# Start-up phase: placement of the decay and bias preparation, the keep-busy matmuls and the first fp16 copies

A Trainium2 kernel in Tile, reviewed for correctness before it was run.

## The reference

~~~python
import numpy as np
import jax
import jax.numpy as jnp
def _softmax(x, axis=-1):
    return jax.nn.softmax(x, axis=axis)
def _gelu(x):
    return jax.nn.gelu(x, approximate=True)
def _silu(x):
    return jax.nn.silu(x)
def _sigmoid(x):
    return jax.nn.sigmoid(x)
def _layernorm(x, axis=-1, eps=1e-05):
    m = jnp.mean(x, axis=axis, keepdims=True)
    v = jnp.var(x, axis=axis, keepdims=True)
    return (x - m) / jnp.sqrt(v + eps)
def _scatter_add(tgt, idx, src, axis=0):
    return tgt.at[idx].add(src)
def _segment_sum(src, seg, n):
    return jax.ops.segment_sum(src, seg, n)
kernel_name = 'mk_prb_d1_jaxref_r4_ecfbfb'
def setup_inputs(seed: int=0):
    np.random.seed(seed)
    _w = jnp.asarray
    def _L0_attn_setup():
        import jax, jax.numpy as jnp
        import numpy as np
        DIM = 512
        HIDDEN = 704
        EPS = 1e-05
        key = jax.random.key(seed)
        ks = jax.random.split(key, 8)
        B, T = (4, 512)
        x = jax.random.normal(ks[0], (B, T, DIM), dtype=jnp.float32)
        Wk = jax.random.normal(ks[1], (HIDDEN, DIM), dtype=jnp.float32) / np.sqrt(DIM)
        Wr = jax.random.normal(ks[2], (HIDDEN, DIM), dtype=jnp.float32) / np.sqrt(DIM)
        Wv = jax.random.normal(ks[3], (DIM, HIDDEN), dtype=jnp.float32) / np.sqrt(HIDDEN)
        time_mix_k = jnp.ones((DIM,), dtype=jnp.float32)
        time_mix_r = jnp.ones((DIM,), dtype=jnp.float32)
        time_decay = jax.random.uniform(ks[4], (HIDDEN,), dtype=jnp.float32, minval=-0.1, maxval=-0.01)
        ln_gamma = jnp.ones((DIM,), dtype=jnp.float32)
        ln_beta = jnp.zeros((DIM,), dtype=jnp.float32)
        return {'x': x, 'time_mix_k': time_mix_k, 'time_mix_r': time_mix_r, 'Wk': Wk, 'Wr': Wr, 'Wv': Wv, 'time_decay': time_decay, 'ln_gamma': ln_gamma, 'ln_beta': ln_beta}
    _L0_attn_in = _L0_attn_setup()
    def _L0_ffn_setup():
        import jax, jax.numpy as jnp
        import numpy as np
        key = jax.random.key(seed)
        k1, k2, k3, k4, k5 = jax.random.split(key, 5)
        B, L, H, N = (2, 512, 512, 2048)
        x = jax.random.normal(k1, (B, L, H), dtype=jnp.float32)
        W0 = jax.random.normal(k2, (N, H), dtype=jnp.float32) * (1.0 / np.sqrt(H))
        bias0 = jax.random.normal(k3, (N,), dtype=jnp.float32) * 0.02
        W1 = jax.random.normal(k4, (H, N), dtype=jnp.float32) * (1.0 / np.sqrt(N))
        bias1 = jax.random.normal(k5, (H,), dtype=jnp.float32) * 0.02
        return {'x': x, 'W0': W0, 'bias0': bias0, 'W1': W1, 'bias1': bias1}
    _L0_ffn_in = _L0_ffn_setup()
    _d = {'L0_attn_x': _L0_attn_in['x'], 'L0_attn_time_mix_k': _L0_attn_in['time_mix_k'], 'L0_attn_time_mix_r': _L0_attn_in['time_mix_r'], 'L0_attn_Wk': _L0_attn_in['Wk'], 'L0_attn_Wr': _L0_attn_in['Wr'], 'L0_attn_Wv': _L0_attn_in['Wv'], 'L0_attn_time_decay': _L0_attn_in['time_decay'], 'L0_attn_ln_gamma': _L0_attn_in['ln_gamma'], 'L0_attn_ln_beta': _L0_attn_in['ln_beta'], 'L0_ffn_W0': _L0_ffn_in['W0'], 'L0_ffn_bias0': _L0_ffn_in['bias0'], 'L0_ffn_W1': _L0_ffn_in['W1'], 'L0_ffn_bias1': _L0_ffn_in['bias1']}
    _x0 = _d['L0_attn_x']
    _d['L0_attn_x'] = jax.random.normal(jax.random.fold_in(jax.random.key(seed), 1), (4, 1024, 512), dtype=_x0.dtype)
    del _x0
    return _d
def reference(L0_attn_x, L0_attn_time_mix_k, L0_attn_time_mix_r, L0_attn_Wk, L0_attn_Wr, L0_attn_Wv, L0_attn_time_decay, L0_attn_ln_gamma, L0_attn_ln_beta, L0_ffn_W0, L0_ffn_bias0, L0_ffn_W1, L0_ffn_bias1):
    def _L0_attn_ref(x, time_mix_k, time_mix_r, Wk, Wr, Wv, time_decay, ln_gamma, ln_beta):
        import jax, jax.numpy as jnp
        import numpy as np
        DIM = 512
        HIDDEN = 704
        EPS = 1e-05
        xx = jnp.concatenate([x[:, 1:2, :], x[:, :-1, :]], axis=1) - x
        k = jnp.einsum('btc,hc->bth', x + xx * time_mix_k, Wk)
        r = jnp.einsum('btc,hc->bth', x + xx * time_mix_r, Wr)
        w = jnp.exp(-jnp.exp(time_decay))
        def step(state, kr):
            k_t, r_t = kr
            state = state * w + jax.nn.relu(k_t)
            return (state, state * r_t)
        B = x.shape[0]
        init = jnp.zeros((B, HIDDEN), dtype=x.dtype)
        _, out = jax.lax.scan(step, init, (jnp.swapaxes(k, 0, 1), jnp.swapaxes(r, 0, 1)))
        out = jnp.swapaxes(out, 0, 1)
        out = jnp.einsum('bth,ch->btc', out, Wv)
        mu = jnp.mean(out, axis=-1, keepdims=True)
        var = jnp.var(out, axis=-1, keepdims=True)
        out = (out - mu) * jax.lax.rsqrt(var + EPS) * ln_gamma + ln_beta
        return out
    def _L0_ffn_ref(x, W0, bias0, W1, bias1):
        import jax, jax.numpy as jnp
        import numpy as np
        B, L, H = x.shape
        X = x.reshape(-1, H).astype(jnp.float16)
        D = jnp.dot(X.astype(jnp.float32), W0.T) + bias0
        D = jax.nn.gelu(D, approximate=False).astype(jnp.float16)
        E = jnp.dot(D.astype(jnp.float32), W1.T) + bias1
        return E.astype(jnp.float16).reshape(B, L, H)
    x = L0_attn_x
    xn = _layernorm(x, axis=-1)
    x = x + _L0_attn_ref(xn, L0_attn_time_mix_k, L0_attn_time_mix_r, L0_attn_Wk, L0_attn_Wr, L0_attn_Wv, L0_attn_time_decay, L0_attn_ln_gamma, L0_attn_ln_beta) + _L0_ffn_ref(xn, L0_ffn_W0, L0_ffn_bias0, L0_ffn_W1, L0_ffn_bias1)
    return x
~~~

## The kernel before

This version passed the check below.

~~~python
from collections import defaultdict
from contextlib import ExitStack
from functools import partial
import concourse.bass as bass
import concourse.tile as tile
from concourse import mybir
from concourse.masks import make_identity
from concourse._compat import with_exitstack
F16 = mybir.dt.float16
F32 = mybir.dt.float32
F32R = mybir.dt.float32r
I32 = mybir.dt.int32
AF = mybir.ActivationFunctionType
ALU = mybir.AluOpType
P = 128
EPS = 1e-5
@with_exitstack
def time_mix_and_gelu_ffn(
    ctx: ExitStack,
    tc: tile.TileContext,
    x: bass.AP,
    mix_k: bass.AP,
    mix_r: bass.AP,
    wkT: bass.AP,
    wrT: bass.AP,
    wvT: bass.AP,
    decay: bass.AP,
    gamma: bass.AP,
    beta: bass.AP,
    w0T: bass.AP,
    bias0: bass.AP,
    w1T: bass.AP,
    bias1: bass.AP,
    out: bass.AP,
):
    nc = tc.nc
    B, T, C = x.shape
    HID = wkT.shape[1]
    N = w0T.shape[1]
    TB = 512
    NS = TB // P
    NC = C // P
    NN = N // P
    Q = 32
    QS = 62
    RAW_OUT = 2
    S = 4096.0
    MASK = -4096
    NF = HID // P
    H0 = NF * P
    HF = P // 2
    assert HID - H0 == HF and TB == C
    blocks = [(b, t) for b in range(B) for t in range(0, T, TB)]
    LAST = len(blocks) - 1
    def pool(name, bufs, **kw):
        return ctx.enter_context(tc.tile_pool(name=name, bufs=bufs, **kw))
    wide = pool("wide", 1)
    const = pool("const", 1)
    ps_mm = pool("ps_mm", 4, space=bass.MemoryType.PSUM)
    ps_e = pool("ps_e", 4, space=bass.MemoryType.PSUM)
    dram = pool("dram", 1, space=bass.MemoryType.DRAM)
    def part(name, dtype=F32R, tag="q", bufs=QS):
        return wide.tile([P, TB], dtype, tag=tag, name=name, bufs=bufs)
    def temp(name):
        return const.tile([P, TB], F32, tag="s", name=name, bufs=6)
    def small(shape, tag, name, bufs=2):
        return const.tile(shape, F32, tag=tag, name=name, bufs=bufs)
    def bank(name):
        return ps_mm.tile([P, TB], F32, tag="mm", name=name)
    def tokens_of(i, s):
        b, t0 = blocks[i]
        return b, slice(t0 + s * P, t0 + (s + 1) * P)
    def load_x(i, name, amid=()):
        xs = const.tile([P, NS, C], F32, tag="x", name=f"{name}_{i}")
        for s in range(NS):
            for load in amid[s : s + 1]:
                load()
            b, rows = tokens_of(i, s)
            nc.sync.dma_start(xs[:, s, :], x[b, rows, :])
        return xs
    FIRST = 3
    sources = (wkT, wrT)
    raw_w = {}
    def load_raw(kind, h):
        w = part(f"w{'kr'[kind]}_{h}", F32)
        raw_w[kind, h] = w.rearrange("p (c k) -> p c k", c=NC)
        src = sources[kind].rearrange("(c p) k -> p c k", p=P)
        nc.sync.dma_start(raw_w[kind, h], src[:, :, h * P : (h + 1) * P])
    ident = part("ident", F32)[:, :P]
    make_identity(nc, ident)
    nhalf = const.tile([P, NS], F32, name="nhalf")
    nc.vector.memset(nhalf, -0.5)
    eps_sb = const.tile([P, 1], F32, name="eps_sb")
    nc.vector.memset(eps_sb, EPS)
    mix_rows = part("mix_rows", F32)[: 2 * NC, :P]
    mix_sb = const.tile([P, 2 * NC], F32, name="mix_sb")
    rest_sb = const.tile([P, 2 * NC], F32, name="rest_sb")
    mk_sb, mr_sb = mix_sb[:, :NC], mix_sb[:, NC:]
    ND = NF + 1
    late_rows = part("late_rows", F32)[: ND + NN, :P]
    nc.gpsimd.memset(late_rows[:, HF:], 0.0)
    late_sb = const.tile([P, ND + NN], F32, name="late_sb")
    w_sb, b0_sb = late_sb[:, :ND], late_sb[:, ND:]
    def rows_of(ap):
        return ap.rearrange("(c p) -> c p", p=P)
    def load_late_rows():
        nc.sync.dma_start(late_rows[:NF], rows_of(decay[:H0]))
        nc.sync.dma_start(
            late_rows[NF:ND, :HF], decay[H0:].rearrange("(c p) -> c p", p=HF)
        )
        nc.sync.dma_start(late_rows[ND:], rows_of(bias0))
    with tc.manual_schedule(engines={nc.sync.engine, nc.scalar.engine}):
        nc.scalar.dma_start(mix_rows[:NC], rows_of(mix_k))
        nc.scalar.dma_start(mix_rows[NC:], rows_of(mix_r))
        x_now = load_x(
            0,
            "x",
            (
                lambda: None,
                lambda: None,
                lambda: [load_raw(0, h) for h in range(FIRST)],
                load_late_rows,
            ),
        )
        for h in range(FIRST):
            load_raw(1, h)
    raw_half = part("raw_half", F32).rearrange("p (two c k) -> p two c k", two=2, c=NC)
    gamma_sb = const.tile([P, C], F32, name="gamma_sb")
    beta_sb = const.tile([P, C], F32, name="beta_sb")
    b1_sb = const.tile([P, C], F32, name="b1_sb")
    wv_raw, wv = {}, {}
    def load_late_constants():
        for h in range(NF + 1):
            wv_raw[h] = part(f"wvraw_{h}", F32)
        for h in range(NF):
            nc.sync.dma_start(wv_raw[h], wvT[h * P : (h + 1) * P, :])
        for half in range(2):
            nc.sync.dma_start(wv_raw[NF][half * HF : (half + 1) * HF], wvT[H0:, :])
        nc.sync.dma_start(gamma_sb, gamma.partition_broadcast(P))
        nc.sync.dma_start(beta_sb, beta.partition_broadcast(P))
        nc.sync.dma_start(b1_sb, bias1.partition_broadcast(P))
    def split(hi, lo, raw):
        nc.scalar.copy(hi, raw)
        nc.vector.tensor_sub(lo, raw, hi.bitcast(F32))
    G = TB // P
    w0h, w0l, w0ls = {}, {}, {}
    w0l_dram = [dram.tile([P, G, NC, P], F32R, name=f"w0d_{g}") for g in range(NN // G)]
    w0_raw = {}
    def load_w0(g, c, **home):
        w0_raw[c, g] = raw = part(f"w0raw_{g}_{c}", F32, **home)
        nc.sync.dma_start(raw, w0T[c * P : (c + 1) * P, g * TB : (g + 1) * TB])
    def split_w0(g, c):
        w0h[c, g], w0l[c, g] = part(f"w0h_{c}_{g}"), part(f"w0l_{c}_{g}")
        split(w0h[c, g], w0l[c, g], w0_raw.pop((c, g)))
    def store_w0l(g):
        for c in range(NC):
            terms = w0l[c, g].rearrange("p (n k) -> p n k", k=P)
            stores.append((w0l_dram[g][:, :, c, :].bitcast(F32), terms.bitcast(F32)))
    def load_w0l(i, n):
        if i > 1:
            w0ls[i, n] = part(f"w0l_{i}_{n}", tag="w0l", bufs=3)
            g, k = divmod(n, G)
            src = w0l_dram[g][:, k].rearrange("p c k -> p (c k)")
            nc.sync.dma_start(w0ls[i, n].bitcast(F32), src.bitcast(F32))
    w1_dram = [dram.tile([P, 2, C], F32R, name=f"w1d_{n}") for n in range(NN)]
    w1_raw = {}
    stores = []
    def store_weights():
        while stores:
            nc.sync.dma_start(*stores.pop(0))
    def load_w1_raw(n):
        w1_raw[n] = part(f"w1raw_{n}", F32)
        nc.sync.dma_start(w1_raw[n], w1T[n * P : (n + 1) * P, :])
    def load_w1(i, n):
        if i == LAST and n >= NN - 2:
            parts = [part(f"w1_{i}_{n}_{p}") for p in range(2)]
            for p in range(2):
                nc.sync.dma_start(parts[p].bitcast(F32), w1_dram[n][:, p, :].bitcast(F32))
            return parts
        w1 = wide.tile([P, 2, C], F32R, tag="w1", name=f"w1_{i}_{n}", bufs=2)
        if i == 0:
            split(w1[:, 0, :], w1[:, 1, :], w1_raw.pop(n))
            stores.append((w1_dram[n].bitcast(F32), w1.bitcast(F32)))
        else:
            nc.sync.dma_start(w1.bitcast(F32), w1_dram[n].bitcast(F32))
        return [w1[:, p, :] for p in range(2)]
    kr_dram = {
        (kind, h): [dram.tile([P, TB], F32R, name=f"krd_{kind}_{h}_{p}") for p in range(3)]
        for kind in range(2)
        for h in range(NF)
    }
    half_w = [part(f"half_w_{kind}", tag="half", bufs=2) for kind in range(2)]
    half_w = [w.rearrange("p (c two k) -> p c two k", c=NC, two=2) for w in half_w]
    def truncated(raw, name):
        u = temp(name)
        nc.vector.tensor_scalar(u.bitcast(I32), raw.bitcast(I32), MASK, None, ALU.bitwise_and)
        return u
    def split_kr(block, kind, h):
        raw = raw_w.pop((kind, h)).rearrange("p c k -> p (c k)")
        name = f"{kind}_{h}"
        u = truncated(raw, f"wu_{name}")
        d = temp(f"wd_{name}")
        nc.vector.tensor_sub(d, raw, u)
        terms = [part(f"wt_{name}_{p}", tag="kr", bufs=6) for p in range(3)]
        nc.scalar.copy(terms[0], u)
        nc.scalar.activation(terms[1], d, AF.Copy, scale=S)
        nc.vector.scalar_tensor_tensor(terms[2], d, -S, u, ALU.mult, ALU.add)
        for p in range(3):
            stores.append((kr_dram[kind, h][p].bitcast(F32), terms[p].bitcast(F32)))
        return [t.rearrange("p (c k) -> p c k", c=NC) for t in terms]
    def split_half():
        u = truncated(raw_half.rearrange("p two c k -> p (two c k)"), "half_u")
        u = u.rearrange("p (two c k) -> p two c k", two=2, c=NC)
        for kind in range(2):
            nc.scalar.copy(half_w[kind][:, :, 0, :], u[:, kind])
            nc.vector.tensor_sub(half_w[kind][:, :, 1, :], raw_half[:, kind], u[:, kind])
    def split_wv(h):
        raw = wv_raw[h]
        u = truncated(raw, f"vu_{h}")
        d = temp(f"vd_{h}")
        nc.vector.tensor_sub(d, raw, u)
        if h < NF:
            wv[h] = [part(f"wv_{h}_{p}") for p in range(3)]
            nc.scalar.copy(wv[h][0], u)
            nc.scalar.activation(wv[h][1], d, AF.Copy, scale=S)
            nc.vector.scalar_tensor_tensor(wv[h][2], d, -S, u, ALU.mult, ALU.add)
        else:
            wv[h] = [part(f"wv_{h}_{p}") for p in range(2)]
            for p, (top, low) in enumerate(((u, d), (d, u))):
                nc.scalar.activation(wv[h][p][:HF], top[:HF], AF.Copy, scale=-S)
                nc.scalar.activation(wv[h][p][HF:], low[HF:], AF.Copy, scale=-S)
    def load_kr(j, kind, h):
        terms = [part(f"kr_{j}_{kind}_{h}_{p}", tag="kr", bufs=6) for p in range(3)]
        for p in range(3):
            nc.sync.dma_start(terms[p].bitcast(F32), kr_dram[kind, h][p].bitcast(F32))
        return [t.rearrange("p (c k) -> p c k", c=NC) for t in terms]
    def split_x(raw, name):
        u = truncated(raw, f"u{name}")
        h, l, m = (part(f"{p}{name}") for p in "hlm")
        nc.scalar.copy(h, u)
        yield
        nc.vector.tensor_sub(l, raw, u)
        yield
        nc.vector.scalar_tensor_tensor(m, l.bitcast(F32), -S, u, ALU.mult, ALU.add)
        return h, l, m
    xnT = const.tile([P, NC, TB + 1], F32, name="xnT")
    last = const.tile([P, NC, 1], F32, name="last")
    carry = const.tile([P, NF + 1], F32, name="carry")
    def rstd_of(var, name):
        n = var.shape[1]
        r = small([P, n], f"rstd{n}", name)
        nc.gpsimd.tensor_scalar_add(r, var, EPS)
        nc.gpsimd.tensor_tensor(r, r, nhalf[:, :n], ALU.pow)
        return r
    def stats_of(mv, s, src, name):
        st6 = small([P, 6], "st6", name)
        nc.vector.bn_stats(st6, src)
        nc.vector.bn_aggr(mv[:, s, :], st6)
    def normalize(dst, src, mean, rstd):
        nc.vector.tensor_scalar(dst, src, mean, rstd, ALU.subtract, ALU.mult)
    norm = {}
    def norm_stats(i, xs, *ss):
        if 0 in ss:
            norm[i] = small([P, NS, 2], "mv", f"mvx_{i}")
        for s in ss:
            stats_of(norm[i], s, xs[:, s, :], f"stx_{i}_{s}")
        if NS - 1 in ss:
            norm[i] = norm[i], rstd_of(norm[i][:, :, 1], f"rx_{i}")
    def norm_apply(i, xs):
        mv, rstd = norm.pop(i)
        for s in range(NS):
            normalize(xs[:, s, :], xs[:, s, :], mv[:, s, 0:1], rstd[:, s : s + 1])
    def transposed(xn, first=0, end=(P // Q) ** 2):
        src = xn.rearrange("p s (c i a) -> p s c i a", c=NC, a=Q)
        dst = xnT[:, :, 1:].rearrange("p c (s j b) -> p s c j b", s=NS, b=Q)
        for k in range(first, end):
            j, i = divmod(k, P // Q)
            nc.vector.transpose(
                dst[i * Q : (i + 1) * Q, :, :, j, :],
                src[j * Q : (j + 1) * Q, :, :, i, :],
            )
    x16s, xks, xrs = {}, {}, {}
    def half_tile(name):
        return const.tile([P, TB], F16, tag="h16", name=name, bufs=NS)
    def x16(i, c):
        x16s[i, c] = half_tile(f"x16_{i}_{c}")
        nc.scalar.copy(x16s[i, c], xnT[:, c, 1:])
    parts_now = {}
    def scaled_now(i, c):
        parts_now[i, c] = [temp(f"x{k}_{i}_{c}") for k in "kr"]
        for kind, dst in enumerate(parts_now[i, c]):
            j = kind * NC + c
            nc.scalar.activation(
                dst, xnT[:, c, 1:], AF.Identity, scale=rest_sb[:, j : j + 1]
            )
    def mixed(i, c):
        t0 = blocks[i][1]
        prior, now = xnT[:, c, :TB], xnT[:, c, 1:]
        if t0 > 0:
            nc.gpsimd.tensor_copy(xnT[:, c, 0:1], last[:, c, :])
        else:
            nc.vector.tensor_copy(xnT[:, c, 0:1], now[:, 0:2][:, 1:2])
        if t0 + TB < T:
            nc.gpsimd.tensor_copy(last[:, c, :], xnT[:, c, TB : TB + 1])
        xk, xr = parts_now.pop((i, c))
        nc.vector.scalar_tensor_tensor(
            xk, prior, mk_sb[:, c : c + 1], xk, ALU.mult, ALU.add
        )
        yield
        nc.vector.scalar_tensor_tensor(
            prior, prior, mr_sb[:, c : c + 1], xr, ALU.mult, ALU.add
        )
        xks[i, c], xrs[i, c] = xk, prior
    def split_xk(i, c):
        xks[i, c] = yield from split_x(xks[i, c], f"k_{i}_{c}")
    def split_xr(i, c):
        xrs[i, c] = yield from split_x(xrs[i, c], f"r_{i}_{c}")
    def ffn_input(i):
        xf = [part(f"xf_{i}_{c}", tag="xf", bufs=4) for c in range(NC)]
        for c in range(NC):
            nc.scalar.copy(xf[c], x16s.pop((i, c)))
        return xf
    def product(dst, w, src, c):
        return nc.tensor.matmul(dst, w[:, c, :], src, start=(c == 0), stop=(c == NC - 1))
    def first_inputs(xs, behind):
        pts = [ps_e.tile([P, TB], F32, tag="pe", name=f"pt_0_{c}") for c in range(NC)]
        idle = bank("idle")
        tiny = bank("small")
        mix_t, late_t = tiny[:, : 2 * NC], tiny[:, 2 * NC : 2 * NC + ND + NN]
        mv = small([P, NS, 2], "mv", "mvx_0")
        dev = small([P, NS], f"rstd{NS}", "rx_0")
        rstds = {}
        for c in range(NC):
            xks[0, c] = part(f"xk_0_{c}", F32)
            xrs[0, c] = part(f"xr_0_{c}", F32)
        zeros = nc.const_aps.tensor(0.0, (P, P), F32)
        def busy(n):
            for _ in range(n):
                nc.tensor.matmul(idle[:, :P], zeros, zeros, start=True, stop=True)
        def stats(s):
            stats_of(mv, s, xs[:, s, :], f"stx_0_{s}")
            rstds[s] = rstd_of(mv[:, s, 1:], f"rx_0_{s}")
        def first_stats():
            sixes = [small([P, 6], "st6", f"stx_0_{s}") for s in range(2)]
            rstds[0] = dev[:, :1]
            nc.vector.bn_stats(sixes[0], xs[:, 0, :])
            nc.vector.bn_aggr(mv[:, 0, :], sixes[0])
            nc.scalar.activation(rstds[0], mv[:, 0, 1:], AF.Sqrt, bias=eps_sb)
            nc.vector.bn_stats(sixes[1], xs[:, 1, :])
            nc.vector.reciprocal(rstds[0], rstds[0])
            normalized(0, slice(0, P))
            normalized(0, slice(P, C))
            nc.vector.bn_aggr(mv[:, 1, :], sixes[1])
            rstds[1] = rstd_of(mv[:, 1, 1:], "rx_0_1")
        def normalized(s, cols=slice(0, C)):
            normalize(xs[:, s, cols], xs[:, s, cols], mv[:, s, 0:1], rstds[s])
        def turned(s):
            for c in range(NC):
                nc.tensor.transpose(
                    pts[c][:, s * P : (s + 1) * P], xs[:, s, c * P : (c + 1) * P], ident
                )
        def mixed_first(kind, c, a, b):
            src = pts[c]
            dst = (xks, xrs)[kind][0, c]
            scaled_x = dst if kind == 0 else temp(f"ar_0_{c}")
            j = kind * NC + c
            m = mix_sb[:, j : j + 1]
            scaled = nc.scalar.activation(
                scaled_x[:, a:b], src[:, a:b], AF.Identity, scale=rest_sb[:, j : j + 1]
            )
            def add(a, b, before):
                return nc.vector.scalar_tensor_tensor(
                    dst[:, a:b], src[:, before], m, scaled_x[:, a:b], ALU.mult, ALU.add
                )
            if a == 0:
                add(0, 1, slice(1, 2))
                a = 1
            return scaled, add(a, b, slice(a - 1, b - 1))
        def products(c, cols):
            for h, pk in enumerate(pks):
                product(pk[:, cols], raw_w[0, h], xks[0, c][:, cols], c)
        with tc.manual_schedule(
            engines={nc.scalar.engine, nc.vector.engine, nc.tensor.engine}
        ):
            nc.scalar.activation(dev[:, 1:2], eps_sb, AF.Sqrt)
            busy(10)
            nc.tensor.transpose(mix_t, mix_rows, ident[: 2 * NC, : 2 * NC])
            first_stats()
            nc.scalar.copy(mix_sb, mix_t)
            nc.scalar.activation(rest_sb, mix_t, AF.Identity, bias=1.0, scale=-1.0)
            turned(0)
            busy(1)
            pks = [bank(f"pk_0_{h}") for h in range(FIRST)]
            groups = [(0,), (1,), (2, 3), ()]
            for tiles, following in zip(groups, groups[1:]):
                cols = slice(tiles[0] * P, (tiles[-1] + 1) * P)
                for c in range(NC):
                    if c == NC // 2:
                        for s in following:
                            normalized(s)
                    mixed_first(0, c, cols.start, cols.stop)
                for c in range(NC):
                    if c == NC - len(following):
                        for s in following:
                            turned(s)
                    products(c, cols)
                if tiles == (0,):
                    stats(2)
                    stats(3)
                elif tiles == (1,):
                    nc.tensor.transpose(late_t, late_rows, ident[: ND + NN, : ND + NN])
                    nc.scalar.copy(late_sb, late_t)
                    nc.scalar.activation(w_sb, w_sb, AF.Exp)
                    nc.scalar.activation(w_sb, w_sb, AF.Exp, scale=-1.0)
            for c in range(NC):
                scaled, added = mixed_first(1, c, 0, TB)
        behind.enter_context(tc.issue_after(scaled.ins))
        behind.enter_context(tc.issue_after(added.ins))
        def first_x16s():
            for c, pt in enumerate(pts):
                x16s[0, c] = half_tile(f"x16_0_{c}")
                nc.scalar.copy(x16s[0, c], pt)
                nc.scalar.copy(last[:, c, :], pt[:, TB - 1 :])
        return first_x16s, pks
    def finished(*steps):
        for work in steps:
            for _ in work or ():
                pass
    def woven(works, jobs):
        def steps():
            for job in jobs:
                yield from job() or ()
                yield
        others = steps()
        while works:
            next(others, None)
            works = [w for w in works if next(w, works) is None]
        finished(others)
    gs, ghs, ks = {}, {}, {}
    def scanned(j, h, hw, dst, src):
        t0 = blocks[j][1]
        nc.vector.tensor_tensor_scan(
            dst[:hw],
            w_sb[:hw, h : h + 1].to_broadcast([hw, TB]),
            src[:hw],
            0.0 if t0 == 0 else carry[:hw, h : h + 1],
            ALU.mult,
            ALU.add,
        )
        if t0 + TB < T:
            nc.gpsimd.tensor_copy(carry[:hw, h : h + 1], dst[:hw, TB - 1 : TB])
    def state_tile(j, h):
        gs[j, h] = part(f"g_{j}_{h}", F32)
        return gs[j, h]
    def gated(j, h, r):
        g = gs[j, h]
        nc.vector.tensor_mul(g, g, r)
        yield
        if j >= RAW_OUT:
            gs[j, h] = yield from split_x(g, f"g_{j}_{h}")
    def gated_half(j, st, r):
        if j >= RAW_OUT:
            g = temp(f"gh_{j}")
            nc.vector.tensor_mul(g[:HF], st[:HF], r)
            yield
            u, l = temp(f"gu_{j}"), temp(f"gl_{j}")
            nc.vector.tensor_scalar(
                u[:HF].bitcast(I32), g[:HF].bitcast(I32), MASK, None, ALU.bitwise_and
            )
            yield
            ghs[j] = part(f"gh_{j}")
            nc.scalar.copy(ghs[j][:HF], u[:HF])
            nc.vector.tensor_sub(l[:HF], g[:HF], u[:HF])
            nc.scalar.copy(ghs[j][HF:], l[:HF])
            return
        def tokens(ap, odd):
            return ap.rearrange("p (s two t) -> p s two t", two=2, t=P)[:, :, odd, :]
        ghs[j] = part(f"gh_{j}", F32)[:, : NS // 2 * P]
        ghs[j] = ghs[j].rearrange("p (s t) -> p s t", t=P)
        for odd in range(2):
            nc.vector.tensor_mul(
                ghs[j][odd * HF : (odd + 1) * HF], tokens(st[:HF], odd), tokens(r, odd)
            )
            yield
    def raw_k(j, h, pk=None):
        if pk is None:
            pk = bank(f"pk_{j}_{h}")
            for c in range(NC):
                product(pk, raw_w[0, h], xks[j, c], c)
        def after():
            rk = temp(f"rk_{j}_{h}")
            nc.scalar.activation(rk, pk, AF.Relu)
            yield
            scanned(j, h, P, state_tile(j, h), rk)
        return after
    def raw_r(j, h):
        pr = bank(f"pr_{j}_{h}")
        for c in range(NC):
            state["pr"] = product(pr, raw_w[1, h], xrs[j, c], c)
        def after():
            yield from gated(j, h, pr)
        return after
    def raw_halves(j):
        sums = [bank(f"pkr_{j}_{q}") for q in range(2)]
        for c in range(NC):
            for q, sum_ in enumerate(sums):
                rows = slice(q * HF, (q + 1) * HF)
                for out_, kind, src in (
                    (sum_[:HF], 0, xks[j, c]),
                    (sum_[HF:], 1, xrs[j, c]),
                ):
                    nc.tensor.matmul(
                        out_,
                        raw_half[rows, kind, c, :],
                        src[rows],
                        start=(c == 0),
                        stop=(c == NC - 1),
                    )
        def after():
            both = temp(f"kr_{j}")
            nc.scalar.copy(both, sums[0])
            nc.vector.tensor_add(both, both, sums[1])
            rk, st = temp(f"rk_{j}_{NF}"), temp(f"st_{j}_{NF}")
            nc.scalar.activation(rk[:HF], both[:HF], AF.Relu)
            yield
            scanned(j, NF, HF, st, rk)
            yield from gated_half(j, st, both[HF:])
        return after
    def three_pass(j, kind, h):
        xs = xks if kind == 0 else xrs
        w = ks.pop((j, kind, h))
        pa, pb = bank(f"pa_{j}_{kind}_{h}"), bank(f"pb_{j}_{kind}_{h}")
        for c in range(NC):
            for p in range(2):
                nc.tensor.matmul(
                    pa,
                    w[p][:, c, :],
                    xs[j, c][p],
                    start=(c == 0 and p == 0),
                    stop=(c == NC - 1 and p == 1),
                )
        for c in range(NC):
            product(pb, w[2], xs[j, c][2], c)
        def after():
            a, y = temp(f"a_{j}_{kind}_{h}"), temp(f"y_{j}_{kind}_{h}")
            nc.scalar.activation(a, pa, AF.Copy, scale=1.0 + 1.0 / S)
            nc.vector.scalar_tensor_tensor(y, pb, -1.0 / S, a, ALU.mult, ALU.add)
            if kind == 0:
                nc.scalar.activation(y, y, AF.Relu)
                yield
                scanned(j, h, P, state_tile(j, h), y)
            else:
                yield from gated(j, h, y)
        return after
    def half_pass(j, kind):
        xs = xks if kind == 0 else xrs
        w = half_w[kind]
        pa = bank(f"ph_{j}_{kind}")
        for c in range(NC):
            for p in range(2):
                nc.tensor.matmul(
                    pa,
                    w[:, c].rearrange("p two k -> p (two k)"),
                    xs[j, c][p],
                    start=(c == 0 and p == 0),
                    stop=(c == NC - 1 and p == 1),
                )
        def after():
            a, y = temp(f"a_{j}_{kind}_{NF}"), temp(f"y_{j}_{kind}_{NF}")
            nc.scalar.copy(a[:HF], pa[HF:])
            nc.vector.tensor_add(y[:HF], pa[:HF], a[:HF])
            if kind == 0:
                nc.scalar.activation(y[:HF], y[:HF], AF.Relu)
                yield
                ks[j] = temp(f"st_{j}_{NF}")
                scanned(j, NF, HF, ks[j], y)
            else:
                yield from gated_half(j, ks.pop(j), y[:HF])
        return after
    pos, zs = {}, {}
    def out_full(i, s):
        pos[s] = bank(f"po_{i}_{s}")
        for h in range(NF):
            nc.tensor.matmul(
                pos[s],
                gs[i, h][:, s * P : (s + 1) * P],
                wv_raw[h],
                start=(h == 0),
                stop=False,
            )
    def out_halves(i, pair):
        for s in pair:
            rows = slice(s % 2 * HF, (s % 2 + 1) * HF)
            for t in range(0, P, HF):
                nc.tensor.matmul(
                    pos[s][t : t + HF],
                    ghs[i][rows, s // 2, t : t + HF],
                    wv_raw[NF][rows],
                    start=False,
                    stop=True,
                )
    def residual(i, s, po):
        mv = small([P, 1, 2], "mv1", f"mvy_{i}_{s}", 4)
        stats_of(mv, 0, po, f"sty_{i}_{s}")
        rstd = rstd_of(mv[:, :, 1], f"ry_{i}_{s}")
        if i >= RAW_OUT:
            yield
        z = zs[i][:, s, :]
        y = temp(f"o_{i}_{s}") if i < RAW_OUT else po
        nc.vector.scalar_tensor_tensor(
            y, po, mv[:, 0, 0:1], gamma_sb, ALU.subtract, ALU.mult
        )
        yield
        nc.vector.scalar_tensor_tensor(y, y, rstd, beta_sb, ALU.mult, ALU.add)
        nc.vector.tensor_add(z, z, y)
    def out_three_pass(i, s):
        cols = slice(s * P, (s + 1) * P)
        pa, pb = bank(f"oa_{i}_{s}"), bank(f"ob_{i}_{s}")
        for h in range(NF):
            for p in range(2):
                nc.tensor.matmul(
                    pa,
                    gs[i, h][p][:, cols],
                    wv[h][p],
                    start=(h == 0 and p == 0),
                    stop=(h == NF - 1 and p == 1),
                )
        for h in range(NF):
            nc.tensor.matmul(pb, gs[i, h][2][:, cols], wv[h][2], start=(h == 0), stop=False)
        for p in range(2):
            nc.tensor.matmul(pb, ghs[i][:, cols], wv[NF][p], start=False, stop=(p == 1))
        def after():
            a, y = temp(f"oa_{i}_{s}"), temp(f"oy_{i}_{s}")
            nc.scalar.activation(a, pa, AF.Copy, scale=1.0 + 1.0 / S)
            nc.vector.scalar_tensor_tensor(y, pb, -1.0 / S, a, ALU.mult, ALU.add)
            yield
            yield from residual(i, s, y)
        return after
    def out_piece(i, s):
        if i >= RAW_OUT:
            return out_three_pass(i, s)
        out_full(i, s)
        if s % 2 == 0:
            return lambda: iter(())
        pair = (s - 1, s)
        out_halves(i, pair)
        def after():
            rests = [residual(i, s, pos.pop(s)) for s in pair]
            for rest in rests:
                next(rest)
            for rest in rests:
                yield
                finished(rest)
        return after
    def rounded(i, s, sum_, cols=slice(0, C), base=None):
        e16 = half_tile(f"e16_{i}_{s}_{cols.start}")[:, : cols.stop - cols.start]
        nc.vector.tensor_add(e16, sum_, (b1_sb if base is None else base)[:, cols])
        return e16
    def finish(i, s, e16, cols=slice(0, C), stores=1):
        z = zs[i][:, s, :]
        b, rows = tokens_of(i, s)
        nc.vector.tensor_add(z[:, cols], z[:, cols], e16)
        width = (cols.stop - cols.start) // stores
        for c0 in range(cols.start, cols.stop, width):
            cut = slice(c0, c0 + width)
            nc.sync.dma_start(out[b, rows, cut], z[:, cut])
    def up(i, n):
        pd = bank(f"pd_{i}_{n}")
        g, k = divmod(n, G)
        cols = slice(k * P, (k + 1) * P)
        low = w0ls.pop((i, n)) if i > 1 else None
        for c in range(NC):
            wl = w0l[c, g][:, cols] if i < 2 else low[:, c * P : (c + 1) * P]
            for p, w in enumerate((w0h[c, g][:, cols], wl)):
                nc.tensor.matmul(
                    pd,
                    w,
                    xf[c],
                    start=(c == 0 and p == 0),
                    stop=(c == NC - 1 and p == 1),
                )
        def after():
            d16 = const.tile([P, TB], F16, tag="d16", name=f"d16_{i}_{n}")
            nc.scalar.activation(d16, pd, AF.Gelu, bias=b0_sb[:, n : n + 1])
            if i == LAST and n >= NN - 2:
                d = part(f"d_{i}_{n}")
            else:
                d = part(f"d_{i}_{n}", tag="d", bufs=3)
            nc.scalar.copy(d, d16)
            return d
        return after
    def down(n, s, d, w1, first=0, end=NN, sum_=None, cols=slice(0, C)):
        for p in range(2):
            nc.tensor.matmul(
                pe[s] if sum_ is None else sum_,
                d[:, s * P : (s + 1) * P],
                w1[p][:, cols],
                start=(n == first and p == 0),
                stop=(n == end - 1 and p == 1),
            )
    def end_by_columns(s, chunks, base):
        first = NN - len(chunks)
        for half in range(2):
            cols = slice(half * C // 2, (half + 1) * C // 2)
            sum_ = bank(f"end_{s}_{half}")[:, : C // 2]
            for n, operands in chunks:
                down(n, s, *operands, first=first, sum_=sum_, cols=cols)
            finish(LAST, s, rounded(LAST, s, sum_, cols, base), cols)
    AHEAD = 2
    state = {}
    behind = ExitStack()
    first_x16s, pks = first_inputs(x_now, behind)
    with tc.manual_schedule(engines={nc.sync.engine}):
        for c in range(NC):
            load_w0(0, c)
        for n in range(AHEAD + 1):
            load_w1_raw(n)
        for h in range(FIRST, NF):
            load_raw(0, h)
            load_raw(1, h)
        for kind, src in enumerate(sources):
            nc.sync.dma_start(
                raw_half[:, kind], src.rearrange("(c p) k -> p c k", p=P)[:, :, H0:]
            )
        for c in range(NC):
            load_w0(1, c)
        x_next = load_x(1, "x")
        for c in range(NC):
            load_w0(2, c)
    def several(fn, *calls):
        for args in calls:
            fn(*args)
    engines = {e.engine for e in (nc.tensor, nc.vector, nc.scalar, nc.sync)}
    with tc.manual_schedule(engines=engines):
        for h in range(FIRST):
            finished(raw_k(0, h, pks[h])())
        first_x16s()
        xf = ffn_input(0)
        finished(raw_r(0, 0)())
        several(split_w0, (0, 0), (0, 1))
        finished(raw_r(0, 1)())
        several(split_w0, (0, 2), (0, 3))
        w1s = [load_w1(0, n) for n in range(AHEAD)]
        finished(raw_r(0, 2)())
        several(split_w0, (1, 0), (1, 1))
        waiting = [(up(0, n)(), w1s[n]) for n in range(AHEAD)]
    behind.close()
    followers = []
    e16s = []
    with tc.manual_schedule(engines=engines):
        for i in range(len(blocks)):
            j = i + 1
            tail = 4 if i == LAST else 0
            by_columns = range(NS // 2, NS) if tail else ()
            pieces, bg, early = defaultdict(list), defaultdict(list), defaultdict(list)
            def put(n, fn, *args):
                bg[n].append(lambda: fn(*args))
            def fetch_kr(block, kind, h):
                fetch = split_kr if (kind, h) in raw_w else load_kr
                ks[block, kind, h] = fetch(block, kind, h)
            def fetch_x():
                state["x"] = load_x(j, "x")
            def fetch_residual():
                zs[i] = load_x(i, "xres")
            def stats(*ss):
                norm_stats(j, state["x"], *ss)
            def turn(first, end):
                transposed(state["x"], first, end)
            full_at = [0, 1, 2, 3, 4, 7, 8, 9, 10, 11]
            half_at, out_at = [5, 6], [12, 13, 14, 15]
            if i == LAST:
                full_at = [0, 1, 2, 2, 3, 4, 5, 6, 7, 8]
                half_at, out_at = [3, 4], [9, 10, 11, 11]
            def piece(n, *work):
                pieces[n].append(work)
            if i == 0:
                state["x"] = x_next
                piece(1, raw_k, i, 3)
                piece(3, raw_r, i, 3)
                piece(5, raw_k, i, 4)
                piece(7, raw_r, i, 4)
                piece(9, raw_halves, i)
                put(0, several, split_kr, (1, 0, 0), (1, 1, 0))
                put(0, several, split_w0, (1, 2), (1, 3))
                for c in range(NC):
                    put(2 + c - (c == 0), split_w0, 2, c)
                    put(3 + c, load_w0, 3, c)
                    put(5 + c, split_w0, 3, c)
                put(1, stats, *range(NS))
                put(3, lambda: norm_apply(j, state["x"]))
                for n, *which in ((1, 0, 1), (3, 0, 2), (5, 0, 3), (7, 0, 4), (7, 1, 1)):
                    put(n, split_kr, 1, *which)
                put(4, turn, 0, 1)
                put(5, turn, 1, 5)
                put(7, turn, 5, 10)
                put(8, turn, 10, 11)
                put(9, turn, 11, 16)
                put(9, load_late_constants)
                put(12, split_half)
                mix_at = (11, 12, 13, 15)
            else:
                order = [(0, h) for h in range(NF)] + [(1, h) for h in range(NF)]
                for k, (kind, h) in enumerate(order):
                    if k == NF:
                        for half in range(2):
                            piece(half_at[half], half_pass, i, half)
                    piece(full_at[k], three_pass, i, kind, h)
                    if k > 1:
                        split_here = (kind, h) in raw_w
                        put(full_at[k - 2 + split_here], fetch_kr, i, kind, h)
                xr_at = {1: (2, 3, 4, 5), LAST: (1, 2, 2, 3)}.get(i, (2, 2, 3, 3))
                for c, n in enumerate(xr_at):
                    put(n, split_xr, i, c)
                if j <= LAST:
                    put(1 if i == 1 else 2, fetch_x)
                    for s in range(NS):
                        put(2 + s // 2 if i == 1 else 4, stats, s)
                    put(4 if i == 1 else 5, lambda: norm_apply(j, state["x"]))
                    turns = (4, 6, 4, 2) if i == 1 else (4, 5, 4, 3)
                    for k in range(sum(turns)):
                        unit = next(n for n in range(4) if k < sum(turns[: n + 1]))
                        put(6 + unit, turn, k, k + 1)
                mix_at = (10, 12, 13, 15) if i == 1 else (10, 12, 13, 14)
            if i == 1:
                for g in range(NN // G):
                    put(4 * g, store_w0l, g)
                for h, n in enumerate((11, 12, 13, 13, 13, 15)):
                    put(n, split_wv, h)
            for s, n in enumerate(out_at):
                piece(n, out_piece, i, s)
            put(11 if j <= LAST else 2, fetch_residual)
            if j <= LAST:
                for c in range(NC):
                    put((10, 10, 11, 12)[c], x16, j, c)
                for c, n in enumerate(mix_at):
                    early[n].append((j, c))
                    put(n, mixed, j, c)
                    put(n + (n == 10), split_xk, j, c)
                put(13, fetch_kr, j, 0, 0)
                put(14, fetch_kr, j, 0, 1)
            pe = [ps_e.tile([P, C], F32, tag="pe", name=f"pe_{i}_{s}") for s in range(NS)]
            for n in range(NN):
                ahead = n + AHEAD
                if ahead == NN and j <= LAST:
                    xf = next_xf
                nxt = (i, ahead) if ahead < NN else (j, ahead - NN)
                gelu = up(*nxt) if nxt[0] <= LAST else None
                works = [follow() for follow in followers]
                works = [w for w in works if next(w, works) is None]
                several(scaled_now, *early[n])
                if i == 0 or n == out_at[0] or (n > out_at[0] and i < RAW_OUT):
                    finished(*works)
                    works = []
                followers = []
                if gelu:
                    d = gelu()
                if ahead + 1 == NN and j <= LAST:
                    next_xf = ffn_input(j)
                if n < NN - tail:
                    operands = waiting.pop(0)
                    for s in range(NS):
                        down(n, s, *operands, end=NN - tail if s in by_columns else NN)
                if gelu and i > 0:
                    waiting.append((d, load_w1(*nxt)))
                two_on = (i, ahead + 2) if ahead + 2 < NN else (j, ahead + 2 - NN)
                if two_on[0] <= LAST:
                    load_w0l(*two_on)
                jobs = [
                    lambda s=s: finish(i - 1, s, e16s[s])
                    for s in (2 * n, 2 * n + 1)
                    if s < len(e16s)
                ]
                for work, *args in pieces[n]:
                    followers.append(work(*args))
                if i == 0 and ahead + 1 < NN:
                    load_w1_raw(ahead + 1)
                woven(works, jobs + bg[n])
                if i == 0:
                    waiting.append((d, load_w1(*nxt)))
                store_weights()
            if not tail:
                e16s = [rounded(i, s, pe[s]) for s in range(NS)]
    finished(*[follow() for follow in followers])
    with tc.manual_schedule(engines={nc.tensor.engine, nc.vector.engine}):
        chunks = list(zip(range(NN - tail, NN), waiting))
        bases = {}
        for s in by_columns:
            bases[s] = temp(f"base_{s}")
            nc.vector.tensor_add(bases[s], pe[s], b1_sb)
        for s in range(NS):
            if s in by_columns:
                end_by_columns(s, chunks, bases[s])
            else:
                for n, operands in chunks:
                    down(n, s, *operands)
                finish(LAST, s, rounded(LAST, s, pe[s]), stores=2)
_TRANSPOSED = {"L0_attn_Wk", "L0_attn_Wr", "L0_attn_Wv", "L0_ffn_W0", "L0_ffn_W1"}
_INS = [
    "L0_attn_x",
    "L0_attn_time_mix_k",
    "L0_attn_time_mix_r",
    "L0_attn_Wk",
    "L0_attn_Wr",
    "L0_attn_Wv",
    "L0_attn_time_decay",
    "L0_attn_ln_gamma",
    "L0_attn_ln_beta",
    "L0_ffn_W0",
    "L0_ffn_bias0",
    "L0_ffn_W1",
    "L0_ffn_bias1",
]
def kernel(**inputs):
    import numpy as np
    import concourse.bacc as bacc
    from concourse.bass_utils import run_bass_kernel_spmd
    nc = bacc.Bacc("TRN2", target_bir_lowering=False, num_devices=1)
    arrays, args = {}, []
    for name in _INS:
        a = np.asarray(inputs[name])
        a = np.ascontiguousarray(a.T if name in _TRANSPOSED else a)
        arrays[f"in_{name}"] = a
        args.append(
            nc.dram_tensor(
                f"in_{name}", a.shape, mybir.dt.from_np(a.dtype), kind="ExternalInput"
            ).ap()
        )
    shape = inputs["L0_attn_x"].shape
    args.append(nc.dram_tensor("out", shape, F32, kind="ExternalOutput").ap())
    with tile.TileContext(nc) as tc:
        time_mix_and_gelu_ffn(tc, *args)
    r = run_bass_kernel_spmd(nc, [arrays], core_ids=[0])
    return r.results[0]["out"]
~~~

## The change

The change shortens the ScalarE path through the first block. The copy of the transposed decay and bias rows and the two Exp activations leave the middle of the token-group loop and run after the last `mixed_first(1, ...)`, so they no longer delay the scaled inputs of the last token group. TensorE gets `busy(6)` after the late transpose, so that it stays busy and its clock stays up while it waits for the next group. The fp16 copies of the first block become per-column, `first_x16(c)`, and the first of them moves ahead of the Relu work.

~~~diff
--- before.py
+++ after.py
@@ -408,21 +408,21 @@
                     stats(2)
                     stats(3)
                 elif tiles == (1,):
                     nc.tensor.transpose(late_t, late_rows, ident[: ND + NN, : ND + NN])
-                    nc.scalar.copy(late_sb, late_t)
-                    nc.scalar.activation(w_sb, w_sb, AF.Exp)
-                    nc.scalar.activation(w_sb, w_sb, AF.Exp, scale=-1.0)
+                    busy(6)
             for c in range(NC):
                 scaled, added = mixed_first(1, c, 0, TB)
+            nc.scalar.copy(late_sb, late_t)
+            nc.scalar.activation(w_sb, w_sb, AF.Exp)
+            scaled = nc.scalar.activation(w_sb, w_sb, AF.Exp, scale=-1.0)
         behind.enter_context(tc.issue_after(scaled.ins))
         behind.enter_context(tc.issue_after(added.ins))
-        def first_x16s():
-            for c, pt in enumerate(pts):
-                x16s[0, c] = half_tile(f"x16_0_{c}")
-                nc.scalar.copy(x16s[0, c], pt)
-                nc.scalar.copy(last[:, c, :], pt[:, TB - 1 :])
-        return first_x16s, pks
+        def first_x16(c):
+            x16s[0, c] = half_tile(f"x16_0_{c}")
+            nc.scalar.copy(x16s[0, c], pts[c])
+            nc.scalar.copy(last[:, c, :], pts[c][:, TB - 1 :])
+        return first_x16, pks
     def finished(*steps):
         for work in steps:
             for _ in work or ():
                 pass
@@ -708,9 +708,9 @@
             finish(LAST, s, rounded(LAST, s, sum_, cols, base), cols)
     AHEAD = 2
     state = {}
     behind = ExitStack()
-    first_x16s, pks = first_inputs(x_now, behind)
+    first_x16, pks = first_inputs(x_now, behind)
     with tc.manual_schedule(engines={nc.sync.engine}):
         for c in range(NC):
             load_w0(0, c)
         for n in range(AHEAD + 1):
@@ -731,11 +731,13 @@
         for args in calls:
             fn(*args)
     engines = {e.engine for e in (nc.tensor, nc.vector, nc.scalar, nc.sync)}
     with tc.manual_schedule(engines=engines):
+        first_x16(0)
         for h in range(FIRST):
             finished(raw_k(0, h, pks[h])())
-        first_x16s()
+        for c in range(1, NC):
+            first_x16(c)
         xf = ffn_input(0)
         finished(raw_r(0, 0)())
         several(split_w0, (0, 0), (0, 1))
         finished(raw_r(0, 1)())
~~~

## The check

The check is the build for the chip, then a run in the instruction-level simulator with its race detector on. The run must end, and the outputs must be finite and agree with the reference within bounds. The ways it can end:

A. it passes
B. a data race: two accesses to the same memory (SBUF, PSUM or DRAM) that nothing orders, a PSUM bank conflict among them
C. a semaphore race: a wait that different increments can meet, or an increment or clear that is not ordered with a wait and can change what the wait sees
D. deadlock or hang: instructions wait on each other for ever, whether the build finds the cycle, the simulator stops, or the run times out
E. NaN or inf turns up in an output or on the way
F. wrong values: finite, but they differ from the reference by more than the check allows
G. a read of memory that was never written or still holds another tile's data, or an access out of bounds
H. the build refuses the kernel: no space, an operand or instruction that the hardware rules do not allow, or a check of the builder such as low-precision accumulation
I. the chip stops the program with an error

## The review, before the run

**PSUM slots of `ps_mm` (highest risk).** `bank()` draws every tile from `ps_mm` under tag "mm" with 4 slots. `ps_e` holds the other 4 banks, and `pts` fills all of them. `first_inputs` takes five tiles from `ps_mm`: `idle`, `tiny`, and `pks` with FIRST = 3.

First writes in TensorE order:
1. `busy(10)` writes `idle`: slot 1.
2. `nc.tensor.transpose(mix_t, ...)` writes `tiny`: slot 2.
3. `turned(0)` writes `pts`, and `busy(1)` writes `idle` again.
4. `products(0, cols)` for tiles (0,) writes pk_0_0 (slot 3), pk_0_1 (slot 4), then pk_0_2, which needs a fifth slot.

Before the change, `busy(1)` was the last access to `idle`. Its slot came free just before `products`, and pk_0_2 took it. `tiny` could not help, because `late_t` is a slice of it and is written and read later.

After the change, `busy(6)` sits in the `tiles == (1,)` branch, and `busy` writes `idle[:, :P]`. A slot is released only after all accessors of its tile, so `idle` now lives until those six matmuls. They come after all products of group (0,) and group (1,) on the same engine. The block is `tc.manual_schedule` over `nc.tensor.engine`, so TensorE keeps the written order and cannot pull `busy(6)` forward.

Could another slot come free first?
- `tiny` waits for the transpose into `late_t`, also later on TensorE, and then for `nc.scalar.copy(late_sb, late_t)`, now later still.
- pk_0_0 and pk_0_1 accumulate through c = 3 and are read by `raw_k(0, h, pks[h])` after the whole block.

All four slots are held by tiles whose remaining accesses follow the blocked matmul. pk_0_2 waits for `idle`, and `idle` waits for an instruction behind pk_0_2's first write. That is a cycle, and slot allocation finds it at build time.

**Other places checked.**
- `late_sb`, `w_sb`: the copy and both Exps are on ScalarE in order. The readers (`scanned`, `up` with `b0_sb`) are traced later and get dependencies. Safe.
- `scaled` is rebound to the last Exp, so `issue_after(scaled.ins)` anchors behind the true last ScalarE instruction of the block. `added` is unchanged. Safe.
- `first_x16(c)`: c = 0 first, then `range(1, NC)`, so all four columns of `x16s` and `last` are written before `ffn_input(0)` reads `x16s`. Tag "h16" has 4 slots for 4 tiles. Safe.
- `pts` readers finish before the four `pe` tiles of block 0 are first written by `down`. Moving one copy earlier does not alter that.
- "s" temporaries: the four `ar_0_c` tiles are released by the adds. Six slots suffice for them and the `rk` tiles that follow.
- Accumulation flags: each `busy` matmul is a complete group with start and stop. By the PSUM page of the Trainium skill ("PSUM — Partial Sum Buffer"), a start clears written-bits over the whole bank. That would matter only if `idle` shared a bank with an open pk group, which slot allocation does not permit.
- Numerics: the same operations on the same values. The idle products are never read.
- No semaphore is written by hand. DMA sources and shapes are unchanged.

The least trustworthy place is `busy(6)` reusing `idle` after `pks` have begun: five tiles live at once in a four-slot tag. The remaining doubt is whether the scheduler might move those matmuls ahead of pk_0_2. The manual order on TensorE speaks against it.

A 4%, B 1%, C 0.5%, D 92%, E 0.3%, F 0.7%, G 0.5%, H 0.9%, I 0.1%.

Forecast: D

## The result

The version deadlocked.

~~~text
DeadlockException: Deadlock detected!
Tile pk_0_2_220 (needed by I-236, InstMatmult from kernel.py::324) is waiting for a slot of tag 'mm' of pool 'ps_mm' (bufs=4); all of that tag's slots are held by idle_172, pk_0_0_218, pk_0_1_219, small_173.
If the tiles on a line above must be live at the same time, raise bufs= for their tag or give some of them another tag.
  line 932, in kernel: with tile.TileContext(nc) as tc:
~~~

## The repair

A later version passed the same check. Against the failing version:

~~~diff
--- before.py
+++ after.py
@@ -325,8 +325,7 @@
     def first_inputs(xs, behind):
         pts = [ps_e.tile([P, TB], F32, tag="pe", name=f"pt_0_{c}") for c in range(NC)]
         idle = bank("idle")
-        tiny = bank("small")
-        mix_t, late_t = tiny[:, : 2 * NC], tiny[:, 2 * NC : 2 * NC + ND + NN]
+        mix_t, late_t = idle[:, P : P + 2 * NC], idle[:, 2 * P : 2 * P + ND + NN]
         mv = small([P, NS, 2], "mv", "mvx_0")
         dev = small([P, NS], f"rstd{NS}", "rx_0")
         rstds = {}
~~~

## Why

**The count.** `ps_mm` is created as `pool("ps_mm", 4, space=bass.MemoryType.PSUM)`, and `bank()` draws every tile from it under tag "mm". `first_inputs` draws five such tiles: `idle`, `tiny` (named "small"), and the three `pks`, since `FIRST = 3`.

**Code order on TensorE.** The block lists `nc.tensor.engine` in `tc.manual_schedule`, so its matmuls and transposes stay as written.

1. `busy(10)` writes `idle`, which takes a slot.
2. The transpose into `mix_t` writes `tiny`, which takes a second.
3. `turned(0)` writes `pts`, which live in `ps_e`; `busy(1)` writes `idle` again.
4. In the first trip of the group loop, tiles is (0,). At c = 0, `products` runs h = 0, 1, 2. The first two products give pk_0_0 and pk_0_1 the last two slots. The third is the first write of pk_0_2. This is the waiter, I-236; the message's line 324 is the `return` line of `product`.
5. The rest of that trip and the products of the second trip follow.
6. In the second trip, tiles is (1,): the transpose into `late_t` (a slice of `tiny`), then `busy(6)` into `idle`.
7. After the loop comes `nc.scalar.copy(late_sb, late_t)`. After the block, `raw_k` reads the `pks`.

The waiter stands at step 4. Every holder still has an access at step 5 or later: `idle` at `busy(6)`, `small` at the `late_t` transpose and its copy, pk_0_0 and pk_0_1 at their further products and the Relu. Those TensorE accesses cannot pass I-236, and I-236 cannot start until one holder is released. The four holders in the message are these four tiles.

**What the change did.** Before it, `busy(1)` was the last use of `idle`. Its slot came free ahead of the products, so at most four tiles were live. `busy(6)` stretched the life of `idle` across the first write of pk_0_2 and made it five. The moved `late_sb` copy lengthens the life of `tiny`, but the `late_t` transpose already held that tile past step 4 in the passing version. The moved copy and Exps are not needed for the cycle, and neither is the split into `first_x16(c)`. A version with those moves and without `busy(6)` was not run.

**The repair.** It deletes `tiny = bank("small")` and places `mix_t` and `late_t` in `idle`, at columns 128 to 135 and 256 to 277 (2·NC = 8 and ND + NN = 22 columns). The tag now needs `idle` and three `pks`: four tiles for four slots, so pk_0_2 finds one free. `busy(6)` and the later copies remain, and that version passed. This is a cure: one live tile is gone, and no check is avoided.

Sharing the bank leaves the values intact, by the code. `busy` writes only columns 0 to 127. Its `start=True` clears written-bits over the bank but not data, as the Trainium skill's "PSUM — Partial Sum Buffer" page states, and nothing accumulates in `mix_t` or `late_t`. The ScalarE reads of these slices now share a bank with the `busy` matmuls and must be ordered with them; the check, which counts PSUM bank conflicts as races, passed.

The message's first advice, a larger `bufs=`, has no room: `ps_mm` and `ps_e` hold four full-bank tiles each, which is all eight banks. What the evidence does not settle is whether the new busy matmuls gain any time.

## On a chip

No program reaches the chip, because the build stops while the `TileContext` is being left. The shortage is one of whole banks: four `pts`, `idle`, `small` and three `pks` make nine full-bank tiles live at once, while the Trainium skill's "PSUM — Partial Sum Buffer" page gives eight banks. The data themselves fit: `busy` writes 128 columns of `idle` that nothing reads, and the repair puts the contents of `small` beside them. This rests on that page, the code, the tool message and the repair.

## The review in hindsight

The forecast was right and named the cause. The deciding step was listing first writes in TensorE order against the four slots, and then asking of each holder where its last access stands: "`idle` now lives until those six matmuls". Ruling out an early release of `tiny` through `late_t`, and any reordering through `tc.manual_schedule`, closed two ways out. The four holders it listed are those in the message.

One small statement goes beyond the code: that before the change "pk_0_2 took it", meaning the slot of `idle`. Which of the three `pks` received that slot is not shown, and the argument does not need it, since four live tiles fit in either case.

## What to carry to other kernels

When a change adds another use of an old scratch tile, even one whose result is never read, recount the tiles of its tag that are live at every first write between the old last use and the new one. On an engine under manual order, a tile that the same engine needs again after a blocked first write cannot free its slot for that write. When PSUM pools already fill all eight banks, raising `bufs=` by itself is no way out; putting small results into unused columns of a tile that must live anyway removes a slot. In PSUM, check then that no accumulation is open in that bank when another start clears its written-bits, and that reads by other engines are ordered with the matmuls into the bank.
